# A change to a kernel

A Trainium2 kernel in raw Bass. Each change is traced through the code before it is run; then its result is given, and at the end why.

## The inputs

The reference program's inputs, by name, type and shape:

~~~text
x: float32 [8, 128, 512]
itok_B_3_7: int32 [8]
itok_Bx16_0_63: int32 [8, 16]
itok_B_207_1644: int32 [8]
L0_cond_A: float32 [8, 512, 16]
L0_cond_B: float32 [8, 16, 512]
L0_attn_weight_qkv: float32 [6144, 512]
L0_attn_weight_proj: float32 [512, 4096]
L0_cond2_Wq: float32 [4096, 512]
L0_cond2_Wk: float32 [1024, 512]
L0_cond2_Wv: float32 [1024, 512]
L0_cond2_Wo: float32 [512, 4096]
L0_cond2_q_norm_w: float32 [128]
L0_cond2_k_norm_w: float32 [128]
L0_cond2_k_cache: float32 [64, 32, 8, 128]
L0_cond2_v_cache: float32 [64, 32, 8, 128]
L0_ffn_W_base: float32 [512, 512]
L0_ffn_b_base: float32 [512]
L0_ffn_W_gate: float32 [8, 512]
L0_ffn_A: float32 [8, 16, 512]
L0_ffn_B: float32 [8, 512, 16]
~~~

## The kernel

This version passes the check below. Parts that the changes do not touch are left out, as marked.

~~~python
from contextlib import ExitStack
import numpy as np
import concourse.bass as bass
from concourse import mybir
F32 = mybir.dt.float32
F32R = mybir.dt.float32r
BF16 = mybir.dt.bfloat16
I32 = mybir.dt.int32
U32 = mybir.dt.uint32
ALU = mybir.AluOpType
ACT = mybir.ActivationFunctionType
AX = mybir.AxisListType
P = 128
N = 8
HID = 512
NC_ = HID // P
R = 16
G = 8
HG = 4
NH = G * HG
PAGE = 32
CACHED = 512
KC = CACHED // P
KEYS = CACHED + P
# ... lines 25 to 29 left out
QW = HG * P
PW = QW + 2 * P
TILES_W = 10
# ... lines 33 to 35 left out
def block_program(nc, x, ids_adapter, table_pages, cache_len, lora_a, lora_b, w_qkv, w_proj, wq, wk, wv, wo,
# ... lines 37 to 40 left out
    with ctx:
        def at(name, shape, dt, kb):
            return nc.alloc_sbuf_tensor_at(name, shape, dt, offset=base0 + int(kb * KB))
        def sem(name):
            return ctx.enter_context(nc.semaphore(name))
# ... lines 46 to 78 left out
        wo_hi = at("wo_hi", [P, 2, HG, HID], F32R, 48)
        wo_lo = at("wo_lo", [P, 2, HG, HID], F32R, 64)
        pT_hi = at("pT_hi", [P, KC + 1, QW], F32R, 80)
        pT_lo = at("pT_lo", [P, KC + 1, QW], F32R, 90)
        sm = at("sm", [P, HG, KEYS], F32, 100)
        oT_hi = at("oT_hi", [P, HG, P], F32R, 110)
        oT_lo = at("oT_lo", [P, HG, P], F32R, 112)
# ... lines 86 to 95 left out
        vraw = at("vraw", [P, 2, KC, P], F32, 192)
        tab = at("tab", [P, 2, 4, P], F32, 196)
        mask = at("mask", [P, 2, KEYS], BF16, 200)
        v_hi = at("v_hi", [P, KC + 1, P], F32R, 202.5)
        v_lo = at("v_lo", [P, KC + 1, P], F32R, 133)
# ... lines 101 to 117 left out
        before = at("before", [P, E, E], F32, 182)
        ident = at("ident", [P, P], F32, 205)
        zl = at("zl", [P, N, R], F32, 205.5)
        SM = 206.0
# ... lines 122 to 133 left out
        rd = at("rd", [P, HG], F32, SM + 0.46875)
# ... lines 135 to 138 left out
        kvown = at("kvown", [P, 2, P], F32, SM + 0.8125)
# ... lines 140 to 142 left out
        ps_a = ctx.enter_context(nc.psum_tensor("ps_a", [P, 2 * HID], F32))
        ps_b = ctx.enter_context(nc.psum_tensor("ps_b", [P, 2 * HID], F32))
        ps_t = [ctx.enter_context(nc.psum_tensor(f"ps_t{i}", [P, HID], F32)) for i in range(2)]
        ps_q = ctx.enter_context(nc.psum_tensor("ps_q", [P, HID], F32))
        ps_o = ctx.enter_context(nc.psum_tensor("ps_o", [P, HID], F32))
# ... lines 148 to 205 left out
        vg_in = [sem(f"vg_in{i}") for i in range(2)]
        init3 = sem("init3")
        t_full = sem("t_full")
        t_hi = sem("t_hi")
        t_lo = sem("t_lo")
        s_full = sem("s_full")
# ... lines 212 to 218 stand in the diff
        st_pool = sem("st_pool")
        st_done = sem("st_done")
        ro_ab = sem("ro_ab")
        rq_done = sem("rq_done")
        kv_copied = sem("kv_copied")
        sqq_done = sem("sqq_done")
# ... lines 225 to 227 left out
        vs_hi = sem("vs_hi")
        vs_lo = sem("vs_lo")
        vc_hi = sem("vc_hi")
        vc_lo = sem("vc_lo")
        pv_full = sem("pv_full")
        o_hi = sem("o_hi")
        o_lo = sem("o_lo")
        f_full = sem("f_full")
        f_done = sem("f_done")
# ... lines 237 to 254 left out
        x2b = sem("x2b")
        eb_ok = sem("eb_ok")
        waits_alone = sem("waits_alone")
        W_FIRST = {0: 0, 1: 1, 2: 3, 3: 4, 4: 6, 5: 7, 6: 9}
        W_COUNT = {0: 1, 1: 2, 2: 1, 3: 2, 4: 1, 5: 2, 6: 1, 7: 0}
        PRO = TILES_W + 3
# ... lines 261 to 267 stand in the diff
            i = sum(len(groups_of(m, last)) for m in range(n)) + groups_of(n, last).index(name)
            return i, (PRO + i) % 2
        LATE_DMAS = 3 + E + 1
        TB_ALL = 32
        TB_ANGLES = 16
        PAIRS = [(s, tp) for s in range(N) for tp in range(s // 2 + 1)]
        def w_dst(wa, wo_t, wpar, t):
            one = bass.ds(wpar, 1)
# ... lines 276 to 278 left out
        def hi_lo_target(name, g, kpar1, lo):
            if name == "K":
                return (kT_hi, kT_lo)[lo][:, kpar1, 0:CACHED], HID
            if name == "k":
                return (kT_hi, kT_lo)[lo][:, kpar1, CACHED:KEYS], P
            if name == "q":
                return (qT_hi, qT_lo)[lo][:, :], HID
            pT = (pT_hi, pT_lo)[lo]
            if name == "DS":
                return pT[:, KC, :], HID
            if name[0] == "D":
                h = int(name[1])
                return pT[:, 0:KC, h * P:(h + 1) * P], HID
            return w_dst((wa_hi, wa_lo)[lo], (wo_hi, wo_lo)[lo], (g + 1) % 2, int(name[1:])), HID
        def wait_alone(eng, s, value):
            eng.wait_ge(s, value)
            eng.sem_inc(waits_alone, 1)
        block = ctx.enter_context(nc.Block())
        @block.sync
        def _(sp):
# ... lines 299 to 309 left out
            for n in range(N):
                a_id = sp.value_load(id_sb[0:1, n:n + 1], min_val=0, max_val=7)
                sp.dma_start(bsel[R * n:R * n + R, :],
                             lora_b[bass.ds(a_id, 1), :, :].rearrange("a r i -> (a r) i")).then_inc(lora_in, 16)
                sp.dma_start(aall[:, n, :, :].rearrange("p j r -> p (j r)"),
                             lora_a[bass.ds(a_id, 1), :, :].rearrange("a (p j) r -> (a p) (j r)", j=NC_)
                             ).then_inc(lora_in, 16)
            def load_weights(g, par):
                sp.dma_start(wraw[:, par, :, :],
                             w_qkv[bass.ds(g * 6 * P, 6 * P), :].rearrange("(t p) o -> p t o", p=P)
# ... lines 320 to 331 left out
            def load_tables(n, par):
                sp.dma_start(tab[:, par, :, :].rearrange("p a d -> p (a d)"), tab_d[n]).then_inc(tab_in[par], 16)
                sp.dma_start(mask[:, par, 0:CACHED], mask_d[n]).then_inc(tab_in[par], 16)
# ... lines 335 to 363 left out
            def step(g, n, last):
                J = g * N + n
                base = g * PER_G + PRO
                if not last and n == 0:
                    wait_alone(sp, t_full, base)
                    load_wtile(g + 1, 0, 0)
                    load_wtile(g + 1, 1, 1)
                for name in groups_of(n, last):
                    if name[0] == "W" and int(name[1:]) + 2 < TILES_W:
                        t = int(name[1:])
                        wait_alone(sp, t_full, base + t_index(n, name, last)[0] + 1)
                        load_wtile(g + 1, t + 2, t % 2)
                if not (last and n >= N - 2):
                    wait_alone(sp, s_read, J * 4 + 4 + 2)
                    load_tables((n + 2) % N, n % 2)
# ... lines 379 to 383 left out
            sp.wait_ge(f_full, N * G)
# ... lines 385 to 403 left out
        def _(pool):
            pool.memset(ident[:], 0.0).then_inc(ident_ok, 1)
            pool.wait_ge(ident_ok, 1)
            pool.affine_select(out=ident[:], in_=ident[:], compare_op=ALU.not_equal, fill=1.0, base=0,
                               pattern=[[-1, P]], channel_multiplier=1).then_inc(ident_ok, 1)
            pool.memset(blockmask[:], 1.0).then_inc(bmask_ok, 1)
            pool.iota(tok[:], pattern=[[0, 1]], base=0, channel_multiplier=1,
                      allow_small_or_imprecise_dtypes=True).then_inc(iota_ok, 1)
            pool.iota(keyidx[:], pattern=[[1, CACHED]], base=0, channel_multiplier=0,
                      allow_small_or_imprecise_dtypes=True).then_inc(iota_ok, 1)
            pool.iota(slot8[:], pattern=[[0, 1]], base=0, channel_multiplier=8).then_inc(iota_ok, 1)
            pool.wait_ge(bmask_ok, 1)
            pool.affine_select(out=blockmask[:], in_=blockmask[:], compare_op=ALU.is_ge, fill=0.0, base=0,
                               pattern=[[-R, N]], channel_multiplier=1).then_inc(bmask_ok, 1)
            pool.wait_ge(bmask_ok, 2)
            pool.affine_select(out=blockmask[:], in_=blockmask[:], compare_op=ALU.is_ge, fill=0.0, base=R - 1,
                               pattern=[[R, N]], channel_multiplier=-1).then_inc(bmask_ok, 1)
            pool.memset(halfs[:], -0.5).then_inc(iota_ok, 1)
            pool.memset(mask[:, :, CACHED:KEYS], 0.0).then_inc(iota_ok, 1)
            pool.wait_ge(pages_in, 16)
            pool.wait_ge(iota_ok, 5)
            for q in range(4):
                rows = slice(PAGE * q, PAGE * q + PAGE)
                pool.tensor_scalar(idx_a[rows, :], pages[rows, :].rearrange("p (m q) -> p m q", q=4)[:, :, q],
                                   float(PAGE * G), float(-PAGE * G * q), ALU.mult, ALU.add).then_inc(idx_ok, 1)
            pool.wait_ge(idx_ok, 4)
            pool.tensor_tensor(idx_a[:], idx_a[:], slot8[:].broadcast_to([P, N * KC]), ALU.add).then_inc(idx_ok, 1)
            pool.wait_ge(idx_ok, 5)
            def gather(rows_d, raw, arrived, idx, n, par):
                for c in range(KC):
                    k = n * KC + c
                    pool.indirect_dma_start(raw[:, par, c, :], None, rows_d,
                                            bass.IndirectOffsetOnAxis(idx[:, k:k + 1].bitcast(U32), 0)
                                            ).then_inc(arrived[par], 16)
            pool.wait_ge(tab_out, 32 * N)
            for n in range(2):
                gather(k_rows, kraw, kg_in, idx_a, n, n)
                gather(v_rows, vraw, vg_in, idx_a, n, n)
            def stats(J, par):
                wait_alone(pool, sq_done, J + 1)
                pool.tensor_scalar(ms[:, par, :], ss[:, par, :], 1.0 / P, EPS_RMS, ALU.mult, ALU.add
                                   ).then_inc(st_pool, 1)
                wait_alone(pool, st_pool, J * 2 + 1)
                pool.tensor_tensor(rs[:, par, :], ms[:, par, :], halfs[:], ALU.pow).then_inc(st_pool, 1)
                wait_alone(pool, st_pool, J * 2 + 2)
                pool.tensor_scalar(qs[:, par, :], rs[:, par, 0:HG], -SCALE, None, ALU.mult).then_inc(st_done, 1)
            stats(0, 0)
            for i in range(2):
                pool.wait_ge(x2_out[i], 16 * (N // 2))
# ... lines 453 to 464 stand in the diff
                    wait_alone(pool, ix_ok, g * 2 + 1)
                idx = idx_a if n < N - 2 else idx_b
# ... lines 467 to 477 stand in the diff
                    pool.tensor_copy(idx_a[:], idx_b[:]).then_inc(ix_ok, 1)
                    wait_alone(pool, ix_ok, g * 2 + 2)
                    wait_alone(pool, kg_in[1], (g * 4 + 5) * 64)
                    wait_alone(pool, vg_in[1], (g * 4 + 5) * 64)
                    wait_alone(pool, kg_in[0], (g * 4 + 5) * 64)
                    wait_alone(pool, vg_in[0], (g * 4 + 5) * 64)
            with pool.Fori(0, G - 1) as g:
                for n in range(N):
                    step(g, n, False)
            for n in range(N):
                step(G - 1, n, True)
            pool.wait_ge(f_full, N * G)
            pool.memset(before[:], 1.0).then_inc(bias_ok, 1)
            pool.wait_ge(bias_ok, 1)
            pool.affine_select(out=before[:], in_=before[:], compare_op=ALU.is_gt, fill=0.0, base=0,
# ... lines 493 to 495 left out
            for n in range(N):
                pool.wait_ge(x2r_in[n % 2], 16 * (n // 2 + 1))
                pool.tensor_tensor(x2r[:, n % 2, :], x2r[:, n % 2, :], bias_b[:], ALU.add).then_inc(x2b, 1)
        def mm3(pe, o, l_hi, l_lo, r_hi, r_lo, start, stop):
            pe.matmul(o, l_hi, r_lo, start=start, stop=False)
            pe.matmul(o, l_lo, r_hi, start=False, stop=False)
            return pe.matmul(o, l_hi, r_hi, start=False, stop=stop)
        @block.tensor
        def _(pe):
            pe.wait_ge(ident_ok, 2)
            for n in range(N):
# ... lines 507 to 509 left out
                for c in range(NC_):
                    mm = pe.transpose(ps_t[n % 2][:, c * P:(c + 1) * P], xin[:, n, c * P:(c + 1) * P], ident[:])
                mm.then_inc(xt_full, 1)
            pe.wait_ge(lora_in, 32 * N)
            for c in range(NC_):
                mm = pe.transpose(ps_q[:, c * P:(c + 1) * P], bsel[:, c * P:(c + 1) * P], ident[:])
            mm.then_inc(bt_full, 1)
# ... lines 517 to 519 left out
            for h in range(2):
                for c in range(NC_):
                    mm = pe.matmul(ps_a[:, h * HID:(h + 1) * HID], bselT[:, c, :],
                                   xT[:, c, 4 * h:4 * h + 4, :].rearrange("p n b -> p (n b)"),
                                   start=(c == 0), stop=(c == NC_ - 1))
                mm.then_inc(zT_full, 1)
            pe.wait_ge(zT_done, 2)
            for n in range(N):
                mm = pe.matmul(ps_o[:, n * R:(n + 1) * R], zlT[:, n, :], ident[:, n * R:(n + 1) * R],
                               start=True, stop=True)
            mm.then_inc(zl_full, 1)
            pe.wait_ge(zl_done, 1)
            def part_a(gp, par):
                g = gp * 2 + par
                t0 = g * 10
                def transposed(i, srcs):
                    pe.wait_ge(t2_done, t0 + i + 1)
                    for c, src in enumerate(srcs):
                        mm = pe.transpose(ps_t[i % 2][:, c * P:(c + 1) * P], src, ident[:])
                    return mm.then_inc(t2_full, 1)
# ... lines 540 to 544 left out
                def fold(t):
                    pe.wait_ge(t2_done, t0 + t + 1 + 2)
                    for j in range(NC_):
                        mm = pe.matmul(ps_a[:, t * P:(t + 1) * P], wT[:, t, j, :], aall[:, :, j, :],
# ... lines 549 to 576 left out
                for h in range(HG):
                    mm = pe.matmul(ps_q[:, h * P:(h + 1) * P], folded[:, h, :], folded[:, 4, :], start=True, stop=True)
                mm.then_inc(mix_full, 1)
# ... lines 580 to 595 left out
            pe.wait_ge(t2_done, 10 * G + 2)
            pe.wait_ge(fv_act, 2 * G + 1)
            pe.wait_ge(fv_dve, 2 * G + 1)
            pe.wait_ge(y_done, 8 * G + 2)
            def z_transposes(k):
                pe.wait_ge(z_done, k + 1)
                for half in range(2):
                    if k >= 1:
                        pe.wait_ge(zt_done, 2 * (k - 1) + half + 1)
                    for i in range(4):
                        g = 4 * half + i
                        mm = pe.transpose(ps_t[half][:, i * P:(i + 1) * P],
                                          z_ring[:, k % 2, g * HG:(g + 1) * HG, :].rearrange("p h m -> p (h m)"),
                                          ident[:])
                    mm.then_inc(zt_full, 1)
            def z_products(k):
# ... lines 612 to 615 left out
                for g in range(G):
                    if g % 4 == 0:
                        pe.wait_ge(zt_done, 2 * k + g // 4 + 1)
                    mm = pe.matmul(o[:, :], zT_ring[:, k % 2, g, :], fold_v[:, tp, g, :],
                                   start=(tp == 0 and g == 0), stop=(tp == s // 2 and g == G - 1))
                if tp == s // 2:
                    mm.then_inc(out2_full, 1)
            def x2_transposes(s):
# ... lines 624 to 626 left out
                for c in range(NC_):
                    mm = pe.transpose(ps_b[:, (s % 2) * HID + c * P:(s % 2) * HID + (c + 1) * P],
                                      x2sb[:, s % 2, c * P:(c + 1) * P], ident[:])
                mm.then_inc(x2t_full, 1)
# ... lines 631 to 639 left out
            pe.sem_inc(pv_full, 1)
            def transposed(idx, bank, outs_ins):
                pe.wait_ge(t_lo, idx + 1)
                for o, i in outs_ins:
                    mm = pe.transpose(ps_t[bank][:, o * P:(o + 1) * P], i, ident[:])
                return mm.then_inc(t_full, 1)
            def w_tile(idx, bank, t, arrivals):
                pe.wait_ge(wt_in[t % 2], arrivals)
                transposed(idx, bank, [(c, wtile[:, t % 2, c * P:(c + 1) * P]) for c in range(NC_)])
            def k_group(idx, bank, g, n):
                pe.wait_ge(kg_in[n % 2], (g * 4 + n // 2 + 1) * 64)
                transposed(idx, bank, [(c, kraw[:, n % 2, c, :]) for c in range(KC)])
            def project_q(n, wpar, cs):
                for c in cs:
                    wh, wl = (w[:, bass.ds(wpar, 1), c, 0:QW].rearrange("p a m -> p (a m)") for w in (wa_hi, wa_lo))
                    mm = mm3(pe, ps_q[:, :], x2T_hi[:, c, n, :], x2T_lo[:, c, n, :], wh, wl, c == 0, c == NC_ - 1)
                if cs[-1] == NC_ - 1:
                    mm.then_inc(aq_full, 1)
            def project_kv(n, wpar):
                for c in range(NC_):
                    wh, wl = (w[:, bass.ds(wpar, 1), c, QW:PW].rearrange("p a m -> p (a m)") for w in (wa_hi, wa_lo))
                    mm = mm3(pe, ps_o[:, 0:2 * P], x2T_hi[:, c, n, :], x2T_lo[:, c, n, :], wh, wl,
                             c == 0, c == NC_ - 1)
                mm.then_inc(akv_full, 1)
            pe.wait_ge(zt_done, 2 * len(PAIRS))
            for t in range(TILES_W):
                w_tile(t, t % 2, t, 16 * (t // 2 + 1))
            pe.wait_ge(x2t_lo, N)
            pe.wait_ge(t_lo, 2 + TILES_W)
            project_q(0, 0, range(NC_))
            project_kv(0, 0)
            k_group(TILES_W, TILES_W % 2, 0, 0)
            pe.wait_ge(rq_done, 1)
# ... lines 673 to 687 stand in the diff
                def scores(h):
                    pe.wait_ge(s_read, J * 4 + h + 1)
                    s, q = ps_s[h % 2], slice(h * P, (h + 1) * P)
                    mm3(pe, s[:, 0:CACHED], qT_hi[:, q], qT_lo[:, q], kT_hi[:, par, 0:CACHED],
                        kT_lo[:, par, 0:CACHED], True, True)
# ... lines 693 to 774 stand in the diff
                if i >= 2:
                    pe.wait_ge(lt_done, i - 1)
                for o, src in outs_ins:
                    mm = pe.transpose(ps_t[i % 2][0:m, o * P:o * P + k], src, ident[0:k, 0:k])
                mm.then_inc(lt_full, 1)
# ... lines 780 to 786 left out
            pe.wait_ge(f_done, N * G + 1)
            def y_transposes(n):
                if n >= 2:
                    pe.wait_ge(yt_done, n - 1)
                for c in range(NC_):
                    mm = pe.transpose(ps_t[n % 2][:, c * P:(c + 1) * P], y[:, n, c * P:(c + 1) * P], ident[:])
                mm.then_inc(yt_full, 1)
# ... lines 794 to 822 left out
        def _(act):
# ... lines 824 to 830 left out
            def part_a(gp, par):
                g = gp * 2 + par
                def copy_group(i):
# ... lines 834 to 838 left out
                    act.activation(dst, src, ACT.Copy).then_inc(t2_done, 1)
# ... lines 840 to 858 left out
            for half in range(2):
                act.wait_ge(smx, 4 * half + 2)
                sc = score[:, 4 * half:4 * half + 4, :, :].rearrange("p s h t -> p (s h t)")
                act.activation(sc, sc, ACT.Exp, scale=SCALE).then_inc(exp2, 1)
            def zt_copy(k):
                for half in range(2):
# ... lines 865 to 867 left out
                    act.activation(zT_ring[:, k % 2, 4 * half:4 * half + 4, :].rearrange("p g m -> p (g m)"),
                                   ps_t[half][:, :], ACT.Copy).then_inc(zt_done, 1)
            def x2_hi(s):
                act.wait_ge(x2t_full, s + 1)
                act.activation(x2T_hi[:, :, s, :],
                               ps_b[:, (s % 2) * HID:(s % 2 + 1) * HID].rearrange("p (c b) -> p c b", c=NC_),
                               ACT.Copy).then_inc(x2t_hi, 1)
# ... lines 875 to 885 left out
            def copy_hi(idx, bank, dst, width=HID):
                act.wait_ge(t_full, idx + 1)
# ... lines 888 to 890 left out
                act.activation(dst, src, ACT.Copy).then_inc(t_hi, 1)
            def squares(J, heads):
                if heads[0] < HG:
                    act.wait_ge(aq_full, J + 1)
                else:
                    act.wait_ge(akv_full, J + 1)
                    act.activation(kvown[:, :, :].rearrange("p a d -> p (a d)"), ps_o[:, 0:2 * P], ACT.Copy
                                   ).then_inc(kv_copied, 1)
                    act.wait_ge(kv_copied, J + 1)
                for h in heads:
                    src = ps_q[:, h * P:(h + 1) * P] if h < HG else kvown[:, 0, :]
                    ins = act.activation(rope_b[:, h, :], src, ACT.Square, accum_out=ss_of(J)[:, h:h + 1])
                ins.then_inc(sq_done if heads[0] == HG else sqq_done, 1)
            ss_par = [0]
            def ss_of(J):
                return ss[:, ss_par[0], :]
            for t in range(TILES_W):
                copy_hi(t, t % 2, w_dst(wa_hi, wo_hi, 0, t))
            squares(0, range(HG))
            squares(0, [HG])
# ... lines 911 to 917 stand in the diff
                nxt = not (last and n == N - 1)
                kpar1 = 1 - n % 2
                def group(name):
# ... lines 921 to 970 stand in the diff
                if i < 4:
                    dst, src = wbT[:, :, i * P:(i + 1) * P], b[:, :].rearrange("p (c m) -> p c m", c=NC_)
                elif i == 4:
                    dst, src = gaT[:, :, 0:P], b[:, :].rearrange("p (c m) -> p c m", c=NC_)
                elif i == 5:
# ... lines 976 to 980 left out
                act.activation(dst, src, ACT.Copy).then_inc(lt_done, 1)
            def y_copy(n):
# ... lines 983 to 986 left out
                act.activation(yT[:, n % 2, :, :].rearrange("p c m -> p (c m)"), ps_t[n % 2][:, :], ACT.Copy
# ... lines 988 to 992 left out
            def hw_copy(n):
                act.wait_ge(ht_full, n + 1)
                act.activation(hwT[:, n % 2, :], ps_q[:, 0:P], ACT.Copy).then_inc(ht_done, 1)
# ... lines 996 to 1004 left out
        def _(dve):
# ... lines 1006 to 1013 left out
            for h in range(2):
                dve.wait_ge(zT_full, h + 1)
                dve.tensor_tensor(zlT[:, 4 * h:4 * h + 4, :],
                                  ps_a[:, h * HID:(h + 1) * HID].rearrange("p (n b) -> p n b", n=4),
                                  blockmask[:, 4 * h:4 * h + 4].unsqueeze(2).broadcast_to([P, 4, P]), ALU.mult
                                  ).then_inc(zT_done, 1)
            dve.wait_ge(zl_full, 1)
            dve.tensor_copy(zl[:, :, :].rearrange("p n r -> p (n r)"), ps_o[:, 0:P]).then_inc(zl_done, 1)
# ... lines 1022 to 1025 left out
            def part_a(gp, par):
                g = gp * 2 + par
                def scores_s(s):
# ... lines 1029 to 1033 left out
                    dve.tensor_tensor(prod[:, s % 2, :, 0:w], src, zz, ALU.mult).then_inc(y_done, 1)
                def sums_s(s):
                    dve.wait_ge(y_done, g * 8 + s + 1 + 2)
                    dve.tensor_reduce(score[:, s, bass.ds(g * HG, HG), 0:s + 1],
                                      prod[:, s % 2, :, 0:R * (s + 1)].rearrange("p h (t r) -> p h t r", r=R),
                                      AX.X, ALU.add).then_inc(y_red, 1)
# ... lines 1040 to 1070 left out
            dve.wait_ge(y_red, 8 * G + 2)
            for half in range(2):
# ... lines 1073 to 1076 left out
                dve.tensor_tensor(sc, sc, rm.unsqueeze(2).broadcast_to([P, 4 * NH, N]), ALU.subtract).then_inc(smx, 1)
                dve.wait_ge(exp2, half + 1)
                rr = rden[:, 4 * NH * half:4 * NH * (half + 1)]
                dve.tensor_reduce(rr, sc, AX.X, ALU.add).then_inc(smx, 1)
                dve.wait_ge(smx, 4 * half + 3)
                dve.reciprocal(rr, rr).then_inc(smx, 1)
                dve.wait_ge(smx, 4 * half + 4)
                dve.tensor_tensor(sc, sc, rr.unsqueeze(2).broadcast_to([P, 4 * NH, N]), ALU.mult).then_inc(prob, 1)
# ... lines 1085 to 1093 left out
            def x2_sum(s):
# ... lines 1095 to 1099 left out
                dve.tensor_tensor(x2sb[:, s % 2, :], ps_o[:, :] if s % 2 == 0 else ps_q[:, :],
                                  xres[:, s % 2, :], ALU.add).then_inc(out2_done, 1)
            def x2_low(s):
                dve.wait_ge(x2t_hi, s + 1)
                dve.tensor_tensor(x2T_lo[:, :, s, :],
                                  ps_b[:, (s % 2) * HID:(s % 2 + 1) * HID].rearrange("p (c b) -> p c b", c=NC_),
                                  x2T_hi[:, :, s, :].bitcast(F32), ALU.subtract).then_inc(x2t_lo, 1)
            def angles():
                dve.wait_ge(small_in, 64)
                dve.wait_ge(iota_ok, 5)
                dve.wait_ge(y_full, 8 * G)
# ... lines 1111 to 1115 left out
                dve.tensor_scalar(pos[:], len_f[:], tok[:, 0:1], None, ALU.add).then_inc(tb, 1)
                dve.wait_ge(tb, 2)
                dve.tensor_tensor(theta[:], pos[:].unsqueeze(2).broadcast_to([P, N, 64]),
                                  freqs[:].unsqueeze(1).broadcast_to([P, N, 64]), ALU.mult).then_inc(tb, 1)
                dve.wait_ge(tb, 3)
                i = 3
                for dst, quarter in ((sin_t, 0.0), (cos_t, 0.25)):
# ... lines 1123 to 1125 left out
                    dve.tensor_scalar(turns2[:], turns[:], magic, None, ALU.add).then_inc(tb, 1)
                    dve.wait_ge(tb, i + 2)
                    dve.tensor_scalar(turns[:], turns2[:], -magic, None, ALU.add).then_inc(tb, 1)
                    dve.wait_ge(tb, i + 3)
                    dve.scalar_tensor_tensor(out=turns2[:], in0=turns[:], scalar=-c1, in1=theta[:],
                                             op0=ALU.mult, op1=ALU.add).then_inc(tb, 1)
                    dve.wait_ge(tb, i + 4)
                    dve.scalar_tensor_tensor(out=dst[:], in0=turns[:], scalar=-c2, in1=turns2[:],
                                             op0=ALU.mult, op1=ALU.add).then_inc(tb, 1)
                    dve.wait_ge(tb, i + 5)
                    i += 5
                dve.tensor_scalar(cos_t[:], cos_t[:], float(np.pi / 2), None, ALU.add).then_inc(tb, 1)
# ... lines 1138 to 1141 left out
            def tables():
                dve.wait_ge(sin_ok, 2)
                for which, w in ((0, qn_b), (2, kn_b)):
                    for half in range(2):
                        wh = w[:, 64 * half:64 * half + 64].unsqueeze(1).broadcast_to([P, N, 64])
                        dve.tensor_tensor(tabs[:, :, which, 64 * half:64 * half + 64], cos_t[:], wh, ALU.mult
                                          ).then_inc(tb, 1)
                    dve.scalar_tensor_tensor(out=tabs[:, :, which + 1, 0:64], in0=sin_t[:], scalar=-1.0,
                                             in1=w[:, 64:128].unsqueeze(1).broadcast_to([P, N, 64]),
                                             op0=ALU.mult, op1=ALU.mult).then_inc(tb, 1)
                    dve.tensor_tensor(tabs[:, :, which + 1, 64:128], sin_t[:],
                                      w[:, 0:64].unsqueeze(1).broadcast_to([P, N, 64]), ALU.mult).then_inc(tb, 1)
# ... lines 1154 to 1179 left out
            dve.sem_inc(t_lo, 2)
            dve.sem_inc(s_read, 2)
            dve.sem_inc(f_done, 1)
            def copy_lo(idx, bank, hi, lo, width=HID):
                dve.wait_ge(t_hi, idx + 1)
# ... lines 1185 to 1187 left out
                dve.tensor_tensor(lo, src, hi.bitcast(F32), ALU.subtract).then_inc(t_lo, 1)
            def rope_q(J, par):
# ... lines 1190 to 1194 left out
                dve.tensor_tensor(rope_a[:, 0:HG, :], q, ta, ALU.mult).then_inc(ro_ab, 1)
                for half in range(2):
                    a, b = 64 * half, 64 * (1 - half)
                    ins = dve.tensor_tensor(rope_b[:, 0:HG, a:a + 64], q[:, :, b:b + 64],
                                            tab[:, par, 1, a:a + 64].unsqueeze(1).broadcast_to([P, HG, 64]), ALU.mult)
                    ins.then_inc(ro_ab, 1)
                dve.wait_ge(ro_ab, (J + 1) * 3)
                dve.tensor_tensor(rope_a[:, 0:HG, :], rope_a[:, 0:HG, :], rope_b[:, 0:HG, :], ALU.add
                                  ).then_inc(rq_done, 1)
            def rope_k(J, par):
                k = kvown[:, 0, :]
                dve.wait_ge(st_done, J + 1)
                r = rs[:, par, HG:HG + 1]
                dve.scalar_tensor_tensor(out=rope_a[:, HG, :], in0=k, scalar=r, in1=tab[:, par, 2, :],
                                         op0=ALU.mult, op1=ALU.mult).then_inc(rk_ab, 1)
                for half in range(2):
                    a, b = 64 * half, 64 * (1 - half)
                    dve.scalar_tensor_tensor(out=rope_b[:, HG, a:a + 64], in0=k[:, b:b + 64], scalar=r,
                                             in1=tab[:, par, 3, a:a + 64], op0=ALU.mult, op1=ALU.mult
                                             ).then_inc(rk_ab, 1)
                dve.wait_ge(rk_ab, (J + 1) * 3)
                dve.tensor_tensor(rope_a[:, HG, :], rope_a[:, HG, :], rope_b[:, HG, :], ALU.add).then_inc(rk_done, 1)
            tab_g = [0, 0]
            def tab_count(J, par):
                g, n = tab_g
                return (g * 4 + n // 2 + 1) * 32
            for t in range(TILES_W):
                copy_lo(t, t % 2, w_dst(wa_hi, wo_hi, 0, t), w_dst(wa_lo, wo_lo, 0, t))
            rope_q(0, 0)
            rope_k(0, 0)
# ... lines 1225 to 1231 stand in the diff
                names = groups_of(n, last)
                nxt = not (last and n == N - 1)
                w = [m for m in names if m[0] == "W"]
                def group(name):
                    i, bank = t_index(n, name, last)
                    hi, width = hi_lo_target(name, g, 1 - par, 0)
                    lo, _ = hi_lo_target(name, g, 1 - par, 1)
                    copy_lo(base + i, bank, hi, lo, width)
                def least(h):
                    wait_alone(dve, s_full, J * 4 + h + 1)
                    if h == 0:
                        wait_alone(dve, st_done, J + 1)
                        wait_alone(dve, tab_in[par], (g * 4 + n // 2 + 1) * 32)
# ... lines 1245 to 1305 stand in the diff
                i = n % 2
                g_ps = ps_b[:, i * HID:i * HID + P + E]
                e, p, sel, keep, wgt = (routes[:, i, m, :] for m in range(5))
                neg_max, total, inv, s2 = (route1[:, i, m:m + 1] for m in range(4))
                gt, eq = pairs[:, i, 0, :, :], pairs[:, i, 1, :, :]
# ... lines 1311 to 1319 left out
                chained(dve.reciprocal(inv, total))
                after_last()
                chained(dve.tensor_scalar(p, e, inv, None, ALU.mult))
# ... lines 1323 to 1328 left out
                chained(dve.tensor_tensor(eq, eq, before[:], ALU.mult))
                after_last()
                chained(dve.tensor_tensor(gt, gt, eq, ALU.add))
                after_last()
                chained(dve.tensor_reduce(sel, gt, AX.X, ALU.add))
# ... lines 1334 to 1336 left out
                chained(dve.tensor_tensor(wgt, keep, p, ALU.mult))
                after_last()
                chained(dve.tensor_reduce(s2, wgt, AX.X, ALU.add))
                after_last()
                chained(dve.reciprocal(inv, s2))
# ... lines 1342 to 1345 left out
                dve.scalar_tensor_tensor(out=hw[:, i, :, :], in0=g_ps[:, 0:P].rearrange("p (e r) -> p e r", r=R),
                                         scalar=inv, in1=wgt.unsqueeze(2).broadcast_to([P, E, R]),
                                         op0=ALU.mult, op1=ALU.mult).then_inc(hw_done, 1)
            def finish(n):
# ... lines 1350 to 1353 left out
                dve.tensor_tensor(fin[:, n % 2, :], ps_a[:, (n % 2) * HID:(n % 2 + 1) * HID], x2r[:, n % 2, :],
                                  ALU.add).then_inc(fin_done, 1)
# ... lines 1356 to 1383 left out
~~~

## The check

Each version is built for the chip and then run in the instruction-level simulator with its race detector on. The run must end, and the outputs must be finite and agree with the reference within bounds. A version can fail by a data race, a semaphore race, a deadlock, NaN or inf, wrong values, a read of memory that it has not written, or a refusal by the build. The simulator fills memory that was never written with NaN and refuses most reads of bytes that still belong to an earlier tile.

## Change 1, to the kernel above

~~~diff
--- before.py
+++ after.py
@@ -212,7 +212,8 @@
         s_read = sem("s_read")
         e_done = sem("e_done")
         r_done = sem("r_done")
-        p_done = sem("p_done")
+        p_dve = sem("p_dve")
+        p_act = sem("p_act")
         aq_full = sem("aq_full")
         akv_full = sem("akv_full")
         sq_done = sem("sq_done")
@@ -261,7 +262,7 @@
         def groups_of(n, last):
             w = [] if last else [f"W{W_FIRST[n] + i}" for i in range(W_COUNT[n])] if W_COUNT[n] else []
             nxt = not (last and n == N - 1)
-            return (["K"] * nxt + w[0:1] + ["D0", "D1"] + w[1:2] + ["D2", "D3", "DS"] + ["q", "k"] * nxt)
+            return w + ["K"] * nxt + ["D0", "D1", "D2"] + ["q"] * nxt + ["D3"] + ["k"] * nxt + ["DS"]
         PER_G = sum(len(groups_of(n, False)) for n in range(N))
         assert PER_G % 2 == 0
         def t_index(n, name, last):
@@ -453,12 +454,6 @@
             def step(g, n, last):
                 J = g * N + n
                 par = n % 2
-                wait_alone(pool, vg_in[par], (g * 4 + n // 2 + 1) * 64)
-                wait_alone(pool, pv_full, J + 1)
-                pool.tensor_copy(v_hi[:, 0:KC, :], vraw[:, par, :, :]).then_inc(vc_hi, 1)
-                wait_alone(pool, vc_hi, J + 1)
-                pool.tensor_tensor(v_lo[:, 0:KC, :], vraw[:, par, :, :], v_hi[:, 0:KC, :].bitcast(F32),
-                                   ALU.subtract).then_inc(vc_lo, 1)
                 more = not (last and n >= N - 2)
                 if n == 0 and not last:
                     pool.tensor_scalar(idx_b[:], idx_a[:], 1.0, None, ALU.add).then_inc(ix_ok, 1)
@@ -467,11 +462,17 @@
                 if more:
                     wait_alone(pool, t_full, g * PER_G + PRO + sum(len(groups_of(m, last)) for m in range(n)))
                     gather(k_rows, kraw, kg_in, idx, (n + 2) % N, par)
-                if not (last and n == N - 1):
-                    stats(J + 1, 1 - par)
+                wait_alone(pool, vg_in[par], (g * 4 + n // 2 + 1) * 64)
+                wait_alone(pool, pv_full, J + 1)
+                pool.tensor_copy(v_hi[:, 0:KC, :], vraw[:, par, :, :]).then_inc(vc_hi, 1)
+                wait_alone(pool, vc_hi, J + 1)
+                pool.tensor_tensor(v_lo[:, 0:KC, :], vraw[:, par, :, :], v_hi[:, 0:KC, :].bitcast(F32),
+                                   ALU.subtract).then_inc(vc_lo, 1)
                 if more:
                     wait_alone(pool, vc_lo, J + 1)
                     gather(v_rows, vraw, vg_in, idx, (n + 2) % N, par)
+                if not (last and n == N - 1):
+                    stats(J + 1, 1 - par)
                 if n == N - 1 and not last:
                     wait_alone(pool, kg_in[1], (g * 4 + 4) * 64)
                     wait_alone(pool, vg_in[1], (g * 4 + 4) * 64)
@@ -673,15 +674,33 @@
             transposed(TILES_W + 1, (TILES_W + 1) % 2, [(h, rope_a[:, h, :]) for h in range(HG)])
             pe.wait_ge(rk_done, 1)
             transposed(TILES_W + 2, TILES_W % 2, [(0, rope_a[:, HG, :])])
-            def step(g, n, last):
+            def values(cs, own_group, last_head_group):
+                for c in cs:
+                    if c == 0:
+                        pe.wait_ge(t_lo, last_head_group + 1 + 2)
+                    if c == KC:
+                        pe.wait_ge(t_lo, own_group + 1 + 2)
+                    mm = mm3(pe, ps_o[:, :], v_hi[:, c, :], v_lo[:, c, :], pT_hi[:, c, :], pT_lo[:, c, :],
+                             c == 0, c == KC)
+                if cs[-1] == KC:
+                    mm.then_inc(pv_full, 1)
+            def out_proj(wpar, heads):
+                for h in heads:
+                    wh, wl = (w[:, bass.ds(wpar, 1), h, :].rearrange("p a m -> p (a m)") for w in (wo_hi, wo_lo))
+                    mm = mm3(pe, ps_o[:, :], oT_hi[:, h, :], oT_lo[:, h, :], wh, wl, h == 0, h == HG - 1)
+                if heads[-1] == HG - 1:
+                    mm.then_inc(f_full, 1)
+            def step(g, n, first, last):
                 J = g * N + n
                 base = g * PER_G + PRO
                 par = n % 2
-                wpar = g % 2
                 names = groups_of(n, last)
+                first = first and n == 0
                 nxt = not (last and n == N - 1)
-                n1, g1 = (n + 1) % N, g + (n == N - 1)
-                wpar1 = g1 % 2
+                n1 = (n + 1) % N
+                wpar1 = (g + (n == N - 1)) % 2
+                wpar0 = (g + (n == 0)) % 2
+                start = base + t_index(n, names[0], last)[0]
                 def idx(name):
                     i, bank = t_index(n, name, last)
                     return base + i, bank
@@ -693,82 +712,69 @@
                     mm3(pe, s[:, CACHED:KEYS], qT_hi[:, q], qT_lo[:, q], kT_hi[:, par, CACHED:KEYS],
                         kT_lo[:, par, CACHED:KEYS], True, True).then_inc(s_full, 1)
                 def probs_group(h):
-                    pe.wait_ge(p_done, J * 4 + h + 1)
+                    pe.wait_ge(p_dve if h < 2 else p_act, J * 2 + h % 2 + 1)
                     transposed(*idx(f"D{h}"), [(c, sm[:, h, c * P:(c + 1) * P]) for c in range(KC)])
-                def own_group():
-                    transposed(*idx("DS"), [(h, sm[:, h, CACHED:KEYS]) for h in range(HG)])
-                def values(cs):
-                    for c in cs:
-                        pe.wait_ge(t_lo, (idx("D3") if c < KC else idx("DS"))[0] + 1 + 2)
-                        mm = mm3(pe, ps_o[:, :], v_hi[:, c, :], v_lo[:, c, :], pT_hi[:, c, :], pT_lo[:, c, :],
-                                 c == 0, c == KC)
-                    if cs[-1] == KC:
-                        mm.then_inc(pv_full, 1)
-                def out_proj(count, heads):
-                    if heads[0] == 0:
-                        pe.wait_ge(o_lo, count)
-                        if nxt:
-                            pe.wait_ge(kv_copied, J + 2)
-                    for h in heads:
-                        wh, wl = (w[:, bass.ds(wpar, 1), h, :].rearrange("p a m -> p (a m)") for w in (wo_hi, wo_lo))
-                        mm = mm3(pe, ps_o[:, :], oT_hi[:, h, :], oT_lo[:, h, :], wh, wl, h == 0, h == HG - 1)
-                    if heads[-1] == HG - 1:
-                        mm.then_inc(f_full, 1)
-                pe.wait_ge(t_lo, base + t_index(n, names[0], last)[0] + 2)
+                pe.wait_ge(t_lo, start + (2 if first else 1))
                 scores(0)
                 scores(1)
+                for name in names:
+                    if name[0] == "W":
+                        t = int(name[1:])
+                        w_tile(*idx(name), t, (g + 1) * (16 * TILES_W // 2) + 16 * (t // 2 + 1))
+                if not first:
+                    pe.wait_ge(f_done, J)
+                    pe.wait_ge(vc_lo, J)
+                    values(range(KC + 1), start - 1, start - 3)
                 if nxt:
-                    k_group(*idx("K"), g1, n1)
+                    k_group(*idx("K"), g + (n == N - 1), n1)
                     pe.wait_ge(rq_done, J + 1)
                     pe.wait_ge(sq_done, J + 1)
                     if n == N - 1:
                         pe.wait_ge(t_lo, base + t_index(6, "W9", last)[0] + 1 + 2)
                     project_q(n1, wpar1, [0, 1])
-                w = [m for m in names if m[0] == "W"]
-                def weights(name):
-                    t = int(name[1:])
-                    w_tile(*idx(name), t, (g + 1) * (16 * TILES_W // 2) + 16 * (t // 2 + 1))
-                if w:
-                    weights(w[0])
+                probs_group(0)
+                scores(2)
                 if nxt:
                     project_q(n1, wpar1, [2, 3])
-                probs_group(0)
+                probs_group(1)
+                scores(3)
+                if not first:
+                    pe.wait_ge(o_lo, J)
                 if nxt:
-                    pe.wait_ge(o_lo if n >= 1 else f_done, J if n >= 1 else J + 1)
                     pe.wait_ge(vs_lo, J + 1)
                     project_kv(n1, wpar1)
-                scores(2)
-                probs_group(1)
-                scores(3)
-                if len(w) > 1:
-                    weights(w[1])
-                if n >= 1:
-                    out_proj(J, [0, 1])
                 probs_group(2)
-                if n >= 1:
-                    out_proj(J, [2, 3])
-                probs_group(3)
-                own_group()
-                pe.wait_ge(vc_lo, J + 1)
-                pe.wait_ge(f_done, J + 1)
-                if nxt and n == 0:
-                    pe.wait_ge(kv_copied, J + 2)
-                values([0, 1])
+                if not first:
+                    if nxt:
+                        pe.wait_ge(kv_copied, J + 2)
+                    out_proj(wpar0, [0])
                 if nxt:
                     pe.wait_ge(rq_done, J + 2)
                     transposed(*idx("q"), [(h, rope_a[:, h, :]) for h in range(HG)])
-                values([2])
+                if not first:
+                    out_proj(wpar0, [1])
+                probs_group(3)
+                if not first:
+                    out_proj(wpar0, [2])
                 if nxt:
                     pe.wait_ge(rk_done, J + 2)
                     transposed(*idx("k"), [(0, rope_a[:, HG, :])])
-                values([3, 4])
-                if n == N - 1:
-                    out_proj(J + 1, range(HG))
-            with pe.Fori(0, G - 1) as g:
+                if not first:
+                    out_proj(wpar0, [3])
+                transposed(*idx("DS"), [(h, sm[:, h, CACHED:KEYS]) for h in range(HG)])
+            for n in range(N):
+                step(0, n, True, False)
+            with pe.Fori(1, G - 1) as g:
                 for n in range(N):
-                    step(g, n, False)
-            for n in range(N):
-                step(G - 1, n, True)
+                    step(g, n, False, False)
+            for n in range(N):
+                step(G - 1, n, False, True)
+            end = (G - 1) * PER_G + PRO + sum(len(groups_of(n, True)) for n in range(N))
+            pe.wait_ge(f_done, G * N)
+            pe.wait_ge(vc_lo, G * N)
+            values(range(KC + 1), end - 1, end - 2)
+            pe.wait_ge(o_lo, G * N)
+            out_proj((G - 1) % 2, range(HG))
             pe.wait_ge(lw_in, 16 * (3 + E + 1))
             pe.wait_ge(t_lo, 2 + PRO + PER_G * (G - 1) + sum(len(groups_of(n, True)) for n in range(N)))
             def late(i, outs_ins, k=P, m=P):
@@ -911,7 +917,11 @@
             copy_hi(TILES_W, TILES_W % 2, kT_hi[:, 0, 0:CACHED])
             copy_hi(TILES_W + 1, (TILES_W + 1) % 2, qT_hi[:, :])
             copy_hi(TILES_W + 2, TILES_W % 2, kT_hi[:, 0, CACHED:KEYS], P)
-            def step(g, n, last):
+            def output_hi(count):
+                act.wait_ge(pv_full, count + 1)
+                act.activation(oT_hi[:, :, :].rearrange("p h m -> p (h m)"), ps_o[:, :], ACT.Copy).then_inc(o_hi, 1)
+            def step(g, n, first, last):
+                first = first and n == 0
                 J = g * N + n
                 base = g * PER_G + PRO
                 names = groups_of(n, last)
@@ -921,50 +931,55 @@
                     i, bank = t_index(n, name, last)
                     dst, width = hi_lo_target(name, g, kpar1, 0)
                     copy_hi(base + i, bank, dst, width)
-                def output_hi(count):
-                    act.wait_ge(pv_full, count + 1)
-                    act.activation(oT_hi[:, :, :].rearrange("p h m -> p (h m)"), ps_o[:, :], ACT.Copy
-                                   ).then_inc(o_hi, 1)
                 def exponentials(h):
                     act.wait_ge(s_read, J * 4 + h + 1 + 2)
                     act.activation(sm[:, h, :], sm[:, h, :], ACT.Exp, bias=mn[:, h:h + 1], scale=-1.0,
                                    accum_out=den[:, h:h + 1]).then_inc(e_done, 1)
-                if n >= 1:
+                def own_v_hi():
+                    act.wait_ge(kv_copied, J + 1)
+                    act.wait_ge(pv_full, J + 1)
+                    act.activation(v_hi[:, KC, :], kvown[:, 1, :], ACT.Copy).then_inc(vs_hi, 1)
+                def normalise(h):
+                    act.wait_ge(r_done, J * 4 + h + 1)
+                    act.activation(sm[:, h, :], sm[:, h, :], ACT.Copy, scale=rd[:, h:h + 1]).then_inc(p_act, 1)
+                w = [m for m in names if m[0] == "W"]
+                exponentials(0)
+                if w:
+                    group(w[0])
+                exponentials(1)
+                if len(w) > 1:
+                    group(w[1])
+                if not first:
                     output_hi(J)
-                act.wait_ge(kv_copied, J + 1)
-                act.wait_ge(pv_full, J + 1)
-                act.activation(v_hi[:, KC, :], kvown[:, 1, :], ACT.Copy).then_inc(vs_hi, 1)
-                exponentials(0)
-                exponentials(1)
-                w = [m for m in names if m[0] == "W"]
+                own_v_hi()
                 if nxt:
                     group("K")
-                if w:
-                    group(w[0])
+                group("D0")
+                exponentials(2)
                 ss_par[0] = 1 - n % 2
                 if nxt:
                     squares(J + 1, range(HG))
-                group("D0")
+                group("D1")
+                normalise(2)
+                exponentials(3)
                 if nxt:
                     squares(J + 1, [HG])
-                group("D1")
-                exponentials(2)
-                if len(w) > 1:
-                    group(w[1])
-                exponentials(3)
                 group("D2")
-                group("D3")
-                group("DS")
+                normalise(3)
                 if nxt:
                     group("q")
+                group("D3")
+                if nxt:
                     group("k")
-                if n == N - 1:
-                    output_hi(J + 1)
-            with act.Fori(0, G - 1) as g:
+                group("DS")
+            for n in range(N):
+                step(0, n, True, False)
+            with act.Fori(1, G - 1) as g:
                 for n in range(N):
-                    step(g, n, False)
-            for n in range(N):
-                step(G - 1, n, True)
+                    step(g, n, False, False)
+            for n in range(N):
+                step(G - 1, n, False, True)
+            output_hi(G * N)
             for i in range(7):
                 act.wait_ge(lt_full, i + 1)
                 b = ps_t[i % 2]
@@ -1225,7 +1240,15 @@
             copy_lo(TILES_W, TILES_W % 2, kT_hi[:, 0, 0:CACHED], kT_lo[:, 0, 0:CACHED])
             copy_lo(TILES_W + 1, (TILES_W + 1) % 2, qT_hi[:, :], qT_lo[:, :])
             copy_lo(TILES_W + 2, TILES_W % 2, kT_hi[:, 0, CACHED:KEYS], kT_lo[:, 0, CACHED:KEYS], P)
-            def step(g, n, last):
+            def output_lo(count):
+                dve.wait_ge(o_hi, count)
+                dve.tensor_tensor(oT_lo[:, :, :].rearrange("p h m -> p (h m)"), ps_o[:, :],
+                                  oT_hi[:, :, :].rearrange("p h m -> p (h m)").bitcast(F32), ALU.subtract
+                                  ).then_inc(o_lo, 1)
+            def add_output(count, m):
+                dve.wait_ge(f_full, count)
+                dve.tensor_tensor(y[:, m, :], ps_o[:, :], y[:, m, :], ALU.add).then_inc(f_done, 1)
+            def step(g, n, first, last):
                 J = g * N + n
                 base = g * PER_G + PRO
                 par = n % 2
@@ -1245,61 +1268,57 @@
                     dve.tensor_tensor_reduce(out=sm[:, h, :], in0=ps_s[h % 2][:, 0:KEYS], in1=mask[:, par, :],
                                              scale=qs[:, par, h:h + 1], scalar=3.0e38, op0=ALU.add, op1=ALU.min,
                                              accum_out=mn[:, h:h + 1]).then_inc(s_read, 1)
-                def normalise(h):
+                def reciprocal(h):
                     dve.wait_ge(e_done, J * 4 + h + 1)
                     dve.reciprocal(rd[:, h:h + 1], den[:, h:h + 1]).then_inc(r_done, 1)
+                def normalise(h):
+                    reciprocal(h)
                     dve.wait_ge(r_done, J * 4 + h + 1)
-                    dve.tensor_scalar(sm[:, h, :], sm[:, h, :], rd[:, h:h + 1], None, ALU.mult).then_inc(p_done, 1)
-                def output_lo(count):
-                    dve.wait_ge(o_hi, count)
-                    dve.tensor_tensor(oT_lo[:, :, :].rearrange("p h m -> p (h m)"), ps_o[:, :],
-                                      oT_hi[:, :, :].rearrange("p h m -> p (h m)").bitcast(F32), ALU.subtract
-                                      ).then_inc(o_lo, 1)
-                def add_output(count, m):
-                    dve.wait_ge(f_full, count)
-                    dve.tensor_tensor(y[:, m, :], ps_o[:, :], y[:, m, :], ALU.add).then_inc(f_done, 1)
+                    dve.tensor_scalar(sm[:, h, :], sm[:, h, :], rd[:, h:h + 1], None, ALU.mult).then_inc(p_dve, 1)
+                if not (first and n < 2):
+                    add_output(J - 1, (n - 2) % N)
                 least(0)
                 least(1)
-                if n >= 1:
+                if w:
+                    group(w[0])
+                normalise(0)
+                normalise(1)
+                if len(w) > 1:
+                    group(w[1])
+                if not (first and n < 1):
                     output_lo(J)
                 dve.wait_ge(vs_hi, J + 1)
-                dve.tensor_tensor(v_lo[:, KC, :], kvown[:, 1, :], v_hi[:, KC, :].bitcast(F32),
-                                  ALU.subtract).then_inc(vs_lo, 1)
+                dve.tensor_tensor(v_lo[:, KC, :], kvown[:, 1, :], v_hi[:, KC, :].bitcast(F32), ALU.subtract
+                                  ).then_inc(vs_lo, 1)
                 if nxt:
                     group("K")
-                normalise(0)
-                if w:
-                    group(w[0])
-                normalise(1)
+                group("D0")
+                least(2)
+                reciprocal(2)
+                group("D1")
+                least(3)
                 tab_g[:] = [g + (n == N - 1), (n + 1) % N]
                 if nxt:
                     rope_q(J + 1, 1 - par)
-                group("D0")
-                least(2)
-                group("D1")
-                normalise(2)
-                least(3)
+                reciprocal(3)
+                group("D2")
                 if nxt:
                     rope_k(J + 1, 1 - par)
-                if len(w) > 1:
-                    group(w[1])
-                normalise(3)
-                group("D2")
-                if n >= 1:
-                    add_output(J, n - 1)
+                    group("q")
                 group("D3")
+                if nxt:
+                    group("k")
                 group("DS")
-                if nxt:
-                    group("q")
-                    group("k")
-                if n == N - 1:
-                    output_lo(J + 1)
-                    add_output(J + 1, n)
-            with dve.Fori(0, G - 1) as g:
+            for n in range(N):
+                step(0, n, True, False)
+            with dve.Fori(1, G - 1) as g:
                 for n in range(N):
-                    step(g, n, False)
-            for n in range(N):
-                step(G - 1, n, True)
+                    step(g, n, False, False)
+            for n in range(N):
+                step(G - 1, n, False, True)
+            add_output(G * N - 1, N - 2)
+            output_lo(G * N)
+            add_output(G * N, N - 1)
             dve.wait_ge(bias_ok, 2)
             RT = 11
             def route(n):
~~~

### Trace

1. The diff, in order.
 - Semaphores: `p_done` becomes `p_dve` and `p_act`.
 - `groups_of`: new order W…, K, D0, D1, D2, q, D3, k, DS.
 - Pool `step`: the K gather moves before the `v_hi`/`v_lo` split, and `stats` moves after the V gather.
 - PE: `values` and `out_proj` for step J-1 now run inside step J. Group 0 is unrolled, the loop is `Fori(1, G - 1)`, and a tail is added. `ps_o`, `ps_q`, `ps_t`, `pT`, `oT` and `wo` are touched.
 - ACT: `output_hi` is delayed one step, and heads 2 and 3 are normalised here with `scale=rd`.
 - DVE: `output_lo` is one step late, `add_output` two late, and `reciprocal` is split off. A tail is added.

2. Do the three engines agree on group order? PE issues w tiles, K, D0, D1, D2, q, D3, k, DS. ACT and DVE call `group` in that order too. A full step has 8 groups, so PER_G = 64 + 10 = 74, which is even, and bank (PRO+i)%2 matches the absolute index parity. `transposed` waits `t_lo >= idx+1`. With `t_lo` starting at 2, that means group idx-2, the last user of that bank, has been read. Closed.

3. Start wait: `start + (2 if first else 1)`. In a normal step DS is start-1, k start-2, D3 start-3 and q start-4. Scores need q and k, so `t_lo` must reach start-2+3 = start+1, as written. At J=0, k is group PRO-1 = start-1, which needs start+2, as written. `values(…, start - 1, start - 3)` names DS and D3. At the tail the final list is D0 D1 D2 D3 DS, so `end - 1` and `end - 2` are right.

4. Is `pT` overwritten before the delayed `values` reads it? D0 of step J is copied by ACT after `t_full`, whose transposes PE issues after `values(J-1)`. The Trainium skill's TensorE page says matmuls start and complete in program order, so the copy follows the read. The same holds for qT: `scores(3)` precedes q. It also holds for `sm`: `least(0)` of J waits `s_full` of J, which PE raises after DS of J-1.

5. `v_hi`/`v_lo` have one buffer for two steps in flight. Pool and `own_v_hi` wait `pv_full >= J+1`. With one initial increment this means values 0..J-1 are finished. PE's `values` in step J waits `vc_lo, J`, which is Pool's step J-1. The own column was covered in step J-1 by `vs_lo, J + 1-1`. For the last step no `vs_lo` wait runs, but DVE writes that column before its D1..DS copies. `values` waits the DS `t_lo` at c == KC, whose increment comes from the later DVE operation on its FIFO queue. `kvown` is rewritten only after `akv_full`, which follows PE's `vs_lo, J + 1`.

6. `ps_o` serves four producers per step. J=5:
 - `values` for 4 waits `f_done >= 5`. DVE's `add_output(4, 3)` at the top of step 5 makes it 1+4 = 5.
 - ACT `output_hi(5)` waits `pv_full` 6, and DVE `output_lo(5)` waits `o_hi` 5.
 - `project_kv` waits `o_lo` 5, ACT copies to `kvown`, and `out_proj` waits `kv_copied` 7 and makes `f_full` 5.
 
 Readers and writers of the bank are ordered throughout.

7. J=0 skips the `kv_copied` wait. Could `values(0)` in step 1 overwrite `ps_o` while ACT still copies key/value 1? Step 0 ends with `pe.wait_ge(rk_done, J + 2)`, that is 2. That needs `rope_k(1)`, which needs `st_done` 2, then Pool `stats(1)`, then `sq_done` 2, which ACT raises after waiting `kv_copied` 2. The order exists through that chain. `project_kv(1)` in step 0 overwrites the first key/value after `vs_lo` 1, which follows `kv_copied` 1.

8. Counts at the ends. `out_proj` runs in steps 1..63 plus the tail, giving 64. `output_hi` runs 63+1 times, and the tail waits `pv_full` 65 = 1+63+1. `add_output` covers counts 1..62 in steps 2..63, then 63 and 64. PE's tail wait `f_done >= 64` equals 1+63, and the later `N * G + 1` is 65. Token `(n - 2) % N`: J=8 gives count 7 and token 6, matching the output of step 6. J=63 gives token 5, then 6 and 7.

9. Weights. `wpar0 = (g + (n == 0)) % 2` picks group g-1's `wo` at n=0. Only W0 is written in that step. The `w_dst` body is partly left out, but `wa` is PW = 768 columns wide, six tiles, so `wo` would be tiles 6..9, first written at n=4. The wait on W9 before projecting for the next group stays. SP loads tile t+2 after tile t's transpose. W1 and W2 at n=1 need loads issued at the top of the group and after W0, so issuing both at once does not need SP's next step.

10. Softmax. `reciprocal` order is 0,1,2,3, so `r_done` J*4+h+1 fits. `p_dve` counts 0,1 and `p_act` counts 2,3 as J*2+h%2+1. ACT's in-place `normalise(2)` follows its own `exponentials(2)` through `e_done`, DVE `reciprocal` and `r_done`. `rd[2]` is rewritten in J+1 after `e_done` of that step, behind the old `normalise(2)` on ACT. A per-partition `scale` is legal on ACTIVATE by the ScalarE page, and `sm` and `rd` are SBUF fp32.

11. Is there a cycle? One middle step:
 - DVE runs least 0, 1, w, normalise 0, 1, and `output_lo`. ACT's exponentials 0 and 1 and w copies feed these, then `pv_full` from PE, whose `values` wait only on earlier-step copies, Pool's previous step and `add_output`.
 - D0: PE needs `p_dve`, already issued. `least(2)` follows D0 on DVE, and ACT's `exponentials(2)` precedes squares and D1, so `reciprocal(2)` before DVE's D1 is served.
 - `least(3)` serves `exponentials(3)`. D2 needs `p_act`, given after `reciprocal(2)`.
 - `normalise(3)` needs `reciprocal(3)`, placed before DVE's D2.
 - q needs `rq_done`, before D2 on DVE. `rope_k` needs `stats`, which follows Pool's split on `pv_full`, already raised by then. k needs q's low copy, placed before D3's.
 
 No cycle. The opening waits of `rope_q` are left out, but squares precede D1 on ACT and `project_q` precedes D1 on PE.

12. Pool gathers. K into `kraw[par]` waits `t_full` to the step's start, and that step's K group was transposed in the previous step. The V gather still waits `vc_lo, J + 1`. `vg_in[par]` has exactly g*4+n//2+1 gathers issued at its wait, so no later DMA can fill it. `ss`, `rs` and `qs` of parity 1-par were last read in step J-1, and `sq_done` follows `o_lo` of step J on DVE.

13. Weighing. No fault was met. The riskiest access is PE's delayed `values` into `ps_o` in step 1, closed by `pe.wait_ge(rk_done, J + 2)`; in later steps it is closed by `pe.wait_ge(f_done, J)`. Remaining doubt lies in left-out waits and in lowering `J - 1` in a loop register. The forecast is that the version passes.

Verdict before the run: it passes the check (chance of passing: 85 in 100).

### Result

The version passed the check.

## Why change 1 passed

A near version failed with a data race:

~~~text
RaceCondition: Single-core race (core 0)
READ(kT_hi_93) without proper synchronization with prior op WRITE(kT_hi_93) which is Activation instruction #227, but this READ is only synchronized with Activation instructions through #226.
Prior Instruction I-6936 : ACT Activation wait:S[t_full]>=13 out=[dt.float32r@kT_hi_93_set+512:[[1280, 128], [1, 128]]] in=[dt.float32@ps_t0_set:[[512, 128], [1, 128]], 0, 1, 0] func=ActivationFunctionType.Copy  update:S[t_hi]++1
[cut]
~~~

From that version to this one:

~~~diff
--- before.py
+++ after.py
@@ -715,5 +715,5 @@
                     pe.wait_ge(p_dve if h < 2 else p_act, J * 2 + h % 2 + 1)
                     transposed(*idx(f"D{h}"), [(c, sm[:, h, c * P:(c + 1) * P]) for c in range(KC)])
-                pe.wait_ge(t_lo, start - 2 + 1 + 2)
+                pe.wait_ge(t_lo, start + (2 if first else 1))
                 scores(0)
                 scores(1)
~~~

The near version breaks at the wait before the first score products. The prologue order is ten weight tiles (groups 0 to 9), K (10), q (11), k (12), so PRO is 13 and `start` is 13 at J=0. `dve.sem_inc(t_lo, 2)` makes "group i split" mean `t_lo` ≥ i+3. Group 12 therefore needs 15.

In later steps the new `groups_of` ends D3, k, DS. There k is `start` - 2, and `start` + 1 suffices. The passing line `pe.wait_ge(t_lo, start + (2 if first else 1))` serves both orders.

The near version wrote `start - 2 + 1 + 2`, which is `start` + 1 everywhere: 14 at J=0. That covers groups up to 11, the q group, only. The message fits: the unordered writer waits `S[t_full]>=13`, so it is group 12's copy into `kT_hi` at offset 512. The read is synchronised through Activation #226, likely q's copy, not #227. The reader is not named; it is likely `scores(0)`, which multiplies `kT_hi[:, par, CACHED:KEYS]`.

The rule comes from the code's own counts: the wait must name the newest group read, and that group's distance from `start` differs between prologue and steady steps.

On a chip. No chip run of this version is shown, and a pass in the simulator leaves that open.

The trace in hindsight. The forecast was right. Step 3 decided it: it derived both constants, `start` + 2 with k at `start` - 1 and `start` + 1 with k at `start` - 2; the near run confirms that `start` + 1 is too low at J=0.

Step 12 is false in "`ss`, `rs` and `qs` of parity 1-par were last read in step J-1". Only `qs` is, by `least`. `rs` was last read by `rope_k(J-1)`, and `ss` by `stats(J-1)`, both called in step J-2. The ordering still holds. Step 6 is false in "four producers per step": PE writes `ps_o` from three, `values`, `project_kv` and `out_proj`. The waits that it lists are as the code has them.

Step 9 rested on the left-out `w_dst` body. Step 11 rested on left-out opening waits of `rope_q`. The pass settles for the simulator these and step 13's doubt about `J - 1`.

Step 13 named `ps_o` riskiest; the near run shows the score wait as the demonstrated break.

To carry over. When a pipelined kernel's group order changes but its prologue keeps the old order, recount each semaphore threshold for the newest group read separately at the first trip and at a steady trip.
